# A change to a kernel

A Trainium2 kernel in raw Bass. Each change is traced through the code before it is run; then its result is given, and at the end why.

## The inputs

From the reference program:

~~~python
kernel_name = 'mk_hybrid_d1_jaxref_r8_54b01c'
~~~

The reference program's inputs, by name, type and shape:

~~~text
L0_attn_a_x: float32 [16, 256, 128]
L0_attn_a_Wq: float32 [128, 128]
L0_attn_a_bq: float32 [128]
L0_attn_a_Wk: float32 [128, 128]
L0_attn_a_bk: float32 [128]
L0_attn_a_Wv: float32 [128, 128]
L0_attn_a_bv: float32 [128]
L0_attn_a_Wo: float32 [128, 128]
L0_attn_a_bo: float32 [128]
L0_attn_b_w_attn: float32 [128, 384]
L0_attn_b_b_attn: float32 [384]
L0_attn_b_w_proj: float32 [128, 128]
L0_attn_b_b_proj: float32 [128]
L0_ffn_w_gate: int32 [384, 128]
L0_ffn_w_up: int32 [384, 128]
L0_ffn_w_down: int32 [128, 384]
~~~

## The kernel

This version passes the check below. Parts that the changes do not touch are left out, as marked.

~~~python
from contextlib import ExitStack
import concourse.bass as bass
from concourse import mybir
import numpy as np
F32 = mybir.dt.float32
BF16 = mybir.dt.bfloat16
F32R = mybir.dt.float32r
I32 = mybir.dt.int32
ALU = mybir.AluOpType
ACT = mybir.ActivationFunctionType
AX = mybir.AxisListType
B, T, D, H = 16, 256, 128, 16
HD = D // H
P = 128
TT = T // P
HIDDEN = 384
NC_H = HIDDEN // P
EPS = 1e-5
SCALE = float(np.float32(1.0) / np.sqrt(np.float32(HD)))
STACKS = 4
PARTS = 3
STACK = PARTS * PARTS * HD
SHIFTED = STACK + PARTS
MASK_ROWS = 48
MASKED = SHIFTED + MASK_ROWS
REST = P - MASK_ROWS
NEG = -1.0e30
BISECTIONS = 28
W_SCALE = float(np.float32(1.0 / 127.0))
Q = 4
SEM = 16
ITEMS = 2 * B
V_ROW = 544
NEAR = 3
GROUPS = 3
WA = dict(q=0, qs=128, k=256, ks=384, bq=512, bqs=513, bk=514, bks=515, v=516, o=644, bvc=772, bo=900)
WA_COLS = 1028
WB = dict(q=0, k=128, v=256, o=384, bq=512, bk=513, bv=514, bvc=642, bo=770)
WB_COLS = 898
CC = dict(ident=0, cos=128, sin=384, invk=640, seg=896)
CC_COLS = 1152
CO = dict(mask=0, maskT=128, key_rows=256, query_rows=512)
CO_COLS = 768
ONCE = dict(set_v=-14, ones=-7, wb=6, masks=8, wf=12, sum_bias=20, fold_bias=22, cast_masks=24, cast_weights=40)
X_REST = {1: (3, 5), 11: (5, 8), 27: (8, 12), 43: (12, 16)}
SPARE = {-16: 34, -10: 60}
SPARE_SCORES = 4
SPARE_END = 29
def x_piece(n):
    return sum(first <= n for first, end in X_REST.values()) - 1
class Places:
    pass
def allocate(nc, ctx):
    m = Places()
    def sb(name, shape, dt=F32):
        return ctx.enter_context(nc.sbuf_tensor(name, shape, dt))
    m.x = sb("x", [P, B * TT, D])
    m.x2 = sb("x2", [P, B * TT, D])
    m.wa = sb("wa", [P, WA_COLS])
    m.wb = sb("wb", [P, WB_COLS])
    m.wf_int = m.x2[:, 0:3 * NC_H, :].rearrange("p c d -> p (c d)").bitcast(I32)
    m.co = m.x2[:, 3 * NC_H:3 * NC_H + CO_COLS // D, :].rearrange("p c d -> p (c d)")
    m.wf = sb("wf", [P, 3 * HIDDEN])
    m.w_gate_up = sb("w_gate_up", [P, 2 * HIDDEN], F32R)
    m.cc = sb("cc", [P, CC_COLS])
    m.ident_b = sb("ident_b", [P, P], BF16)
    m.mask_b = sb("mask_b", [P, P], BF16)
    m.maskT_b = sb("maskT_b", [P, P], BF16)
    m.neghalf = sb("neghalf", [P, 4])
    m.one_rows = sb("one_rows", [PARTS * H, T], BF16)
    m.zero_rows = sb("zero_rows", [PARTS * H, T], BF16)
    m.mask_rows = sb("mask_rows", [MASK_ROWS, 2, T], BF16)
    m.bias = sb("out_bias", [P, 2, D])
    m.bq_scaled = sb("bq_scaled", [P, 1])
    m.qs = [sb(f"q_stack{r}", [P, H, T], BF16) for r in range(STACKS)]
    m.ks = [sb(f"k_stack{r}", [P, H, T], BF16) for r in range(STACKS)]
    m.v = [sb(f"v_ext{r}", [P, TT, V_ROW]) for r in range(STACKS)]
    m.pt = sb("probs_t", [P, GROUPS, Q, 2 * T])
    m.a_stats = sb("a_bn_out", [P, TT, 6])
# ... lines 80 to 99 left out
    m.parts = sb("qk_parts", [P, PARTS, 2, T], BF16)
    m.nm = sb("neg_shift", [P, STACKS, H, TT])
    m.nm_rest = sb("neg_shift_rest", [P, H, TT])
    m.nm_parts = sb("neg_shift_parts", [P, TT, PARTS, H], BF16)
# ... lines 104 to 124 left out
    m.banks = ctx.enter_context(nc.psum_tensor("banks", [P, 8, 512], F32))
    m.passed = {e.engine: ctx.enter_context(nc.semaphore(f"passed_{n}"))
                for n, e in (("sp", nc.sync), ("pool", nc.gpsimd), ("dve", nc.vector), ("act", nc.scalar), ("pe", nc.tensor))}
    return m
def v_windows(v, tt):
    return v[:, tt, 0:32 * H].rearrange("p (h c) -> p h c", c=32)
def v_soft(v, tt, first):
    halves = v[:, tt, 0:528].rearrange("p (g x) -> p g x", g=2)[:, :, 0:256]
    return halves.rearrange("p g (e c) -> p g e c", c=32)[:, :, :, first:first + HD]
def v_plain(v, tt):
    groups = v[:, tt, 0:V_ROW].rearrange("p (g x) -> p g x", g=Q)[:, :, 0:128]
    return groups.rearrange("p g (i c) -> p g i c", c=32)[:, :, :, 0:HD]
def is_soft(n):
    return n < B
def wait(eng, s, value):
    if value > 0:
        eng.wait_ge(s, value)
FIRST_STEP = -32
LAST_STEP = 16 * (ITEMS - 1) + 96
AT = dict(a_bn=-29, a_aggr=-28, a_rstd=-27, a_norm=-24, xT=-23, q=-21, k=-18, v=-17,
# ... lines 145 to 151 left out
PLAIN = dict(a_bn=-30, a_norm=-25, v=-16, take_v=-14, store_k=-13, load_q=-13, shift_split_plain=20, shift=22,
             load_shift=23, load_rden=61, xb=67, f_aggr=72, up1=85, hid1=89, down=92)
LATE = ("xb", "proj", "residual", "f_bn", "f_aggr", "f_rstd", "f_norm", "fxT", "gu0", "gu1", "gu2", "up0", "up1", "up2",
        "hid0", "hid1", "hid2", "down", "f_residual", "store_x")
SECOND = dict(a_bn=-17, a_aggr=-17, a_rstd=-17, a_norm=-16, xT=-15, q=-14, cos_q=-14, sin_q=-14,
              k=-13, cos_k=-13, sin_k=-13, v=-10, take_v=-9, split_q=-13, split_k=-12, store_q=-7, load_q=-5,
              store_k=-5, load_k=-2)
def turn(n, what):
    if n == 1 and what in SECOND:
        return SECOND[what]
    nearer = min(16, 4 * (n - B + 1)) if n >= B and what in LATE else 0
    at = AT[what] if is_soft(n) else PLAIN.get(what, AT[what])
    return 16 * n + at - nearer
TURNS = {what: {turn(n, what): n for n in range(ITEMS)} for what in AT}
def due(step, what):
    return TURNS[what].get(step)
def spare_products(step):
    if step in SPARE:
        return SPARE[step]
    return SPARE_SCORES if 0 <= step < SPARE_END and not any(dense_uses(step)) else 0
DENSE_USES = ("q", "k", "v", "fxT", "shift", "gu0", "gu1", "gu2", "xT", "down", "proj")
DENSE_BANKS = (5, 6, 7)
def dense_uses(step):
    for use in DENSE_USES:
        n = due(step, use)
        if n is not None and (use != "k" or is_soft(n)):
            yield use, n
def number_dense_uses():
    order = [u for step in range(FIRST_STEP, LAST_STEP) for u in dense_uses(step)]
    return {u: divmod(i, len(DENSE_BANKS)) for i, u in enumerate(order)}
def q_steps(n):
    return 4 * min(n, B) + 3 * max(n - B, 0)
def wait_apart(m, eng, s, value):
    if not isinstance(value, int):
        eng.wait_ge(s, value)
        eng.sem_inc(m.passed[eng.engine], 1)
    elif value > 0:
        eng.wait_ge(s, value)
class Programs:
    pass
def general_programs(nc, ctx, m, io):
    def sem(name):
        return ctx.enter_context(nc.semaphore(f"g_{name}"))
# ... lines 195 to 232 left out
    q_image = nc.dram_tensor("g_q_image", [5, P, T], BF16, kind="Internal").ap()
    k_image = nc.dram_tensor("g_k_image", [PARTS, P, T], BF16, kind="Internal").ap()
# ... lines 235 to 247 left out
    qs, ks, v = m.qs[0], m.ks[0], m.v[0]
    USES = ("xT", "q", "v", "shift", "proj")
    def used(b, use):
        return b * len(USES) + USES.index(use)
    def tile(x, b, tt):
        return x[:, bass.ds(b * TT + tt, 1), :].rearrange("p o d -> p (o d)")
    def batches(eng, batch):
        batch(0)
        with eng.Fori(1, B) as b:
            batch(b)
    def sp_program(sp):
        def batch(b):
# ... lines 260 to 268 left out
            for rep in range(PARTS):
                rows = slice(rep * PARTS * HD, (rep + 1) * PARTS * HD)
                sp.dma_start(qs[rows, :, :], q_rows[rep * HD:(rep + PARTS) * HD]).then_inc(stack_loaded, SEM)
                sp.dma_start(ks[rows, :, :], k_rows[0:PARTS * HD]).then_inc(stack_loaded, SEM)
            wait_apart(m, sp, dense_free, used(b, "shift") + 1)
            sp.dma_start(qs[STACK:SHIFTED, :, :], m.nmT[:, :]).then_inc(shift_rows, SEM)
            wait_apart(m, sp, f_done, b + 1)
            sp.dma_start(out_d[:, bass.ds(b * TT, TT), :], m.x2[:, bass.ds(b * TT, TT), :]).then_inc(stored, SEM)
        batches(sp, batch)
        sp.wait_ge(stored, B * SEM)
    def pool_program(pool):
        def split(b, which):
            step, done, store, each = ((q_step, q_split, q_stored, 2 * SEM), (k_step, k_split, k_stored, SEM))[which]
            qk = m.qk[:, which, :]
            wait_apart(m, pool, dense_free, used(b, "q") + 1)
            wait_apart(m, pool, store, b * each)
            pool.tensor_copy(m.parts[:, 0, which, :], qk).then_inc(step, 1)
            wait_apart(m, pool, step, b * 3 + 1)
            pool.tensor_tensor(qk, qk, m.parts[:, 0, which, :], ALU.subtract).then_inc(step, 1)
            wait_apart(m, pool, step, b * 3 + 2)
            pool.tensor_copy(m.parts[:, 1, which, :], qk).then_inc(step, 1)
            wait_apart(m, pool, step, b * 3 + 3)
            pool.tensor_tensor(m.parts[:, 2, which, :], qk, m.parts[:, 1, which, :], ALU.subtract).then_inc(done, 1)
        def batch(b):
            wait_apart(m, pool, var_ready, b * TT + TT)
# ... lines 294 to 308 left out
            pool.tensor_tensor(out[2], m.nm_rest[:, :, :], out[1], ALU.subtract).then_inc(shift_split, 1)
            wait_apart(m, pool, dense_free, b * len(USES))
            for tt in range(TT):
                pool.tensor_tensor(m.xb[:, tt, :], tile(m.x, b, tt), w[:, at["bo"]:at["bo"] + D], ALU.add)\
# ... lines 313 to 318 left out
    def dve_program(dve):
# ... lines 320 to 366 left out
        def batch(b):
            for tt in range(TT):
                dve.bn_stats(m.a_stats[:, tt, :], tile(m.x, b, tt)).then_inc(ln_stats, 1)
            wait_apart(m, dve, ln_stats, b * TT + TT)
            for tt in range(TT):
# ... lines 372 to 391 left out
            dve.tensor_tensor(m.x2[:, bass.ds(b * TT, TT), :], dense[:, 0:TT * D].rearrange("p (q d) -> p q d", q=TT),
                              m.xb[:, :, :], ALU.add).then_inc(dense_free, 1)
            wait_apart(m, dve, dense_free, (b + 1) * len(USES))
            for tt in range(TT):
                dve.bn_stats(m.f_stats[:, tt, :], tile(m.x2, b, tt)).then_inc(f_stats, 1)
            wait_apart(m, dve, f_stats, b * TT + TT)
            for tt in range(TT):
# ... lines 399 to 434 left out
    def pe_program(pe):
        def batch(b):
# ... lines 437 to 452 left out
            for h in range(H):
                wait_apart(m, pe, reduced, b * H + (h - 1))
                scores = score_banks[:, h % 2, :]
                for qt in range(TT):
# ... lines 457 to 459 left out
                    ins = pe.matmul(scores[:, first + size - P:first + size], m.ident_b[:, :], m.mask_b[:, :],
                                    start=False, stop=True, skip_group_check=True)
                ins.then_inc(scores_ready, 1)
            wait_apart(m, pe, shift_split, b + 1)
            wait_apart(m, pe, dense_free, used(b, "shift"))
            for qt in range(TT):
                ins = pe.transpose(dense_b[0:PARTS * H, 0, qt * P:(qt + 1) * P],
                                   m.nm_parts[:, qt, :, :].rearrange("p s h -> p (s h)"), m.ident_b[:, :])
            ins.then_inc(dense_full, 1)
            wait_apart(m, pe, shift_rows, (b + 1) * SEM)
            for j in range(H):
                wait_apart(m, pe, probs_ready, b * H + (j - 1))
                shifted = shifted_banks[:, j % 2, :]
                for kt in range(TT):
                    first = kt * T
                    pe.matmul(shifted[:, first:first + T - kt * P], ks[0:SHIFTED, j, kt * P:(kt + 1) * P],
                              qs[0:SHIFTED, j, kt * P:T], start=True, stop=True)
                    ins = pe.matmul(shifted[:, first:first + P], m.ident_b[:, :], m.maskT_b[:, :],
                                    start=False, stop=True, skip_group_check=True)
                ins.then_inc(shifted_ready, 1)
                if j % Q == Q - 1:
# ... lines 481 to 484 left out
                    for kt in range(TT):
                        for i in range(Q):
                            ins = pe.matmul(out_bank[32 * i:32 * i + 32, kt * P:T], v_windows(v, kt)[:, Q * g + i, :],
                                            m.pt[:, g % 2, i, kt * T:(kt + 1) * T - kt * P],
                                            start=(g == 0 and kt == 0), stop=(kt == TT - 1), skip_group_check=True)
                    ins.then_inc(pv_done, 1)
            wait_apart(m, pe, ot_ready, b + 1)
# ... lines 492 to 514 left out
    programs.sp = sp_program
# ... lines 516 to 518 left out
    programs.pe = pe_program
    return programs
def main_phase(nc, ctx, m, io):
    def sem(name):
        return ctx.enter_context(nc.semaphore(name))
# ... lines 524 to 528 left out
    x_near_loaded = sem("x_near_loaded")
    x_rest_loaded = [sem(f"x_rest_loaded{i}") for i in range(len(X_REST))]
    masks_loaded = sem("masks_loaded")
    wf_loaded = sem("wf_loaded")
    wb_loaded = sem("wb_loaded")
    ones_set = sem("ones_set")
    mask_rows_cast = sem("mask_rows_cast")
    mask_rows_loaded = sem("mask_rows_loaded")
    ones_rows = sem("ones_rows")
    consts = sem("consts")
# ... lines 539 to 558 left out
    f_high = sem("f_high")
    full = [sem(f"dense_full{i}") for i in range(len(DENSE_BANKS))]
    freed = [sem(f"dense_freed{i}") for i in range(len(DENSE_BANKS))]
    q_step = sem("q_step")
    k_step = sem("k_step")
# ... lines 564 to 594 left out
    q_image = nc.dram_tensor("q_image", [5, P, T], BF16, kind="Internal").ap()
    k_image = nc.dram_tensor("k_image", [PARTS, P, T], BF16, kind="Internal").ap()
    o_image = nc.dram_tensor("o_image", [2, Q, 4, HD, T], F32, kind="Internal").ap()
    r_image = nc.dram_tensor("r_image", [H, T], F32, kind="Internal").ap()
# ... lines 599 to 609 left out
    def bank(use, n):
        return m.banks[:, DENSE_BANKS[place[use, n][1]], :]
    def wait_filled(eng, use, n):
        turn, i = place[use, n]
        eng.wait_ge(full[i], turn + 1)
    def wait_freed(eng, use, n):
        turn, i = place[use, n]
        eng.wait_ge(freed[i], turn + 1)
    def wait_for_turn(eng, use, n):
        turn, i = place[use, n]
        wait(eng, freed[i], turn)
    def fills(ins, use, n):
        ins.then_inc(full[place[use, n][1]], 1)
    def frees(ins, use, n):
        ins.then_inc(freed[place[use, n][1]], 1)
    def q_loads(n):
        return 3 * n + max(n - B, 0)
    def weights(n):
        return (m.wa, WA) if is_soft(n) else (m.wb, WB)
    def tiles(x, n):
        b = n % B
        return x[:, b * TT:(b + 1) * TT, :]
    def home(n):
        return m.x if is_soft(n) else m.x2
    general = general_programs(nc, ctx, m, io)
    with nc.Block() as block:
        @block.sync
        def _(sp):
            def store_q(n):
                sp.wait_ge(q_split, n + 1)
                wait(sp, q_loaded, q_loads(n) * SEM)
                sp.dma_start(q_image[0:3].rearrange("s p t -> p s t"), m.parts[:, :, 0, :]).then_inc(q_stored, SEM)
                sp.dma_start(q_image[3:5].rearrange("s p t -> p s t"), m.parts[:, 0:2, 0, :]).then_inc(q_stored, SEM)
            def store_k(n):
                sp.wait_ge(k_split, n + 1)
                wait(sp, k_loaded, n * (3 * SEM))
                sp.dma_start(k_image.rearrange("s p t -> p s t"), m.parts[:, :, 1, :]).then_inc(k_stored, SEM)
            def load_q(n):
                r = n % STACKS
                sp.wait_ge(q_stored, (n + 1) * (2 * SEM))
                wait(sp, shifted_ready, (n - STACKS + 1) * H)
                for rep in range(PARTS):
                    rows = slice(rep * PARTS * HD, (rep + 1) * PARTS * HD)
                    sp.dma_start(m.qs[r][rows, :, :], q_rows[rep * HD:(rep + PARTS) * HD]).then_inc(q_loaded, SEM)
                if not is_soft(n):
                    sp.dma_start(m.qs[r][STACK:SHIFTED, :, :], m.zero_rows[:, :]).then_inc(q_loaded, SEM)
            def load_mask_rows(r, which):
                stack = (m.ks, m.qs)[which][r]
                sp.wait_ge(mask_rows_cast, 2)
                src = m.mask_rows[:, which, :].rearrange("c (o t) -> c o t", o=1).broadcast_to((MASK_ROWS, H, T))
                sp.dma_start(stack[SHIFTED:MASKED, :, :], src).then_inc(mask_rows_loaded, SEM)
            def load_k(n):
                r = n % STACKS
                sp.wait_ge(k_stored, (n + 1) * SEM)
                wait(sp, shifted_ready, (n - STACKS + 1) * H)
                for rep in range(PARTS):
                    rows = slice(rep * PARTS * HD, (rep + 1) * PARTS * HD)
                    sp.dma_start(m.ks[r][rows, :, :], k_rows[0:PARTS * HD]).then_inc(k_loaded, SEM)
            def load_shift(n):
                wait_freed(sp, "shift", n)
                sp.dma_start(m.qs[n % STACKS][STACK:SHIFTED, :, :], m.nmT[:, :]).then_inc(shift_rows, SEM)
            def store_out(n):
                sp.wait_ge(ot_ready, n + 1)
                wait(sp, oc_loaded, n * (2 * SEM))
                wait(sp, den_loaded, n * (2 * SEM))
                for g in range(2):
                    sp.dma_start(o_image[g].rearrange("i c d t -> (i c d) t"), m.ot[:, g, :])\
                      .then_inc(ot_stored, SEM)
            def load_out(n):
                sp.wait_ge(ot_stored, (n + 1) * (2 * SEM))
                wait(sp, rden_ready, n)
                for c in range(2):
                    src = o_image[:, :, 2 + c, 0, :].rearrange("g i (s t) -> (g i) s t", t=32)
                    sp.dma_start(m.den[64 * c:64 * c + 64, :], src).then_inc(den_loaded, SEM)
                wait(sp, ocn_ready, n)
                for c in range(2):
                    src = o_image[:, :, c, :, :].rearrange("g i d t -> (g i) d t")
                    sp.dma_start(m.oc[64 * c:64 * c + 64, :], src).then_inc(oc_loaded, SEM)
            def store_rden(n):
                sp.wait_ge(rden_ready, n + 1)
                wait(sp, rden_loaded, n * SEM)
                sp.dma_start(r_image.rearrange("h (s t) -> (h s) t", t=32), m.rden_c[:, :]).then_inc(rden_stored, SEM)
            def load_rden(n):
                sp.wait_ge(rden_stored, (n + 1) * SEM)
                wait(sp, ocn_ready, n)
                src = r_image.rearrange("h (o t) -> h o t", o=1).broadcast_to((H, HD, T))
                sp.dma_start(m.rden[:, :], src).then_inc(rden_loaded, SEM)
            def store_x(n):
                wait_freed(sp, "down", n)
                sp.dma_start(tiles(out_d, n), tiles(m.x2, n)).then_inc(out_stored, SEM)
# ... lines 700 to 705 left out
            for step in range(FIRST_STEP, LAST_STEP):
                if step == ONCE["ones"]:
                    sp.wait_ge(ones_set, 2)
                    for r in range(STACKS):
                        sp.dma_start(m.ks[r][STACK:SHIFTED, :, :], m.one_rows[:, :]).then_inc(ones_rows, SEM)
                if step in X_REST:
                    first, end = X_REST[step]
                    sp.dma_start(m.x[:, first * TT:end * TT, :], x_d[:, first * TT:end * TT, :])\
                      .then_inc(x_rest_loaded[x_piece(first)], SEM)
                if step == ONCE["wb"]:
                    sp.dma_start(m.wb[:, :], io["wb"]).then_inc(wb_loaded, SEM)
# ... lines 717 to 741 left out
                n, j = divmod(step - 3 * H, H)
                if 0 <= n < 2 * STACKS and j == 9:
                    load_mask_rows(*divmod(n, 2))
            sp.wait_ge(flag_step, 3)
# ... lines 746 to 751 left out
        def _(pool):
            def rstd_a(n):
                pool.wait_ge(a_eps, n + 1)
                wait(pool, a_xhat, n * TT)
                pool.tensor_tensor(m.a_rstd[:, :], m.a_ve[:, :], m.neghalf[:, 0:TT], ALU.pow).then_inc(a_rstd, 1)
                pool.tensor_scalar(m.a_neg[:, :], m.a_mv[:, :, 0], -1.0, None, ALU.mult).then_inc(a_rstd, 1)
                pool.wait_ge(a_rstd, 2 * n + 2)
                pool.tensor_tensor(m.a_bias[:, :], m.a_neg[:, :], m.a_rstd[:, :], ALU.mult).then_inc(a_bias, 1)
            def rstd_f(n):
                pool.wait_ge(f_eps, n + 1)
                wait(pool, f_xhat, n * TT)
                pool.tensor_tensor(m.f_rstd[:, :], m.f_ve[:, :], m.neghalf[:, 0:TT], ALU.pow).then_inc(f_rstd, 1)
                pool.tensor_scalar(m.f_neg[:, :], m.f_mv[:, :, 0], -1.0, None, ALU.mult).then_inc(f_rstd, 1)
                pool.wait_ge(f_rstd, 2 * n + 2)
                pool.tensor_tensor(m.f_bias[:, :], m.f_neg[:, :], m.f_rstd[:, :], ALU.mult).then_inc(f_bias, 1)
            def split(n, which):
                step, done, stored, each = ((q_step, q_split, q_stored, 2 * SEM), (k_step, k_split, k_stored, SEM))[which]
                base = q_steps(n)
                qk = m.qk[:, which, :]
                high, middle, low = (m.parts[:, s, which, :] for s in range(PARTS))
                wait_freed(pool, "k" if which and is_soft(n) else "q", n)
                if is_soft(n):
                    pool.tensor_tensor(qk, m.tc[:, which, :], m.ts[:, which, :], ALU.add).then_inc(step, 1)
                    base += 1
                    pool.wait_ge(step, base)
# ... lines 777 to 784 left out
            def split_shift(n):
# ... lines 786 to 789 left out
                if n > 0:
                    wait_filled(pool, "shift", n - 1)
                nm = m.nm[:, n % STACKS, :, :]
                out = [m.nm_parts[:, :, s, :].rearrange("p q h -> p h q") for s in range(PARTS)]
                pool.tensor_copy(out[0], nm).then_inc(shift_step, 1)
# ... lines 795 to 800 left out
            def note_excess(n):
                pool.wait_ge(tau_step, (n - B) * 3 + 3)
                pool.tensor_tensor(m.excess[:, n - B, :, :], m.z8[:, n % 2, :, :, 7], m.nm[:, n % STACKS, :, :], ALU.add)\
                    .then_inc(excess_ready, 1)
            def add_bias(n):
                if n == 0:
                    pool.wait_ge(bias_ready, 2)
                else:
                    wait_freed(pool, "proj", n - 1)
                kind = 0 if is_soft(n) else 1
                for tt in range(TT):
                    pool.tensor_tensor(m.xb[:, tt, :], tiles(m.x, n)[:, tt, :], m.bias[:, kind, :], ALU.add)\
                        .then_inc(xb_ready, 1)
            def normalise(n):
                pool.wait_ge(oc_loaded, (n + 1) * (2 * SEM))
                pool.wait_ge(rden_loaded, (n + 1) * SEM)
                if n > 0:
                    wait_filled(pool, "proj", n - 1)
                pool.tensor_tensor(m.ocn[:, :], m.oc[:, :], m.rden[:, :], ALU.mult).then_inc(ocn_ready, 1)
            def hidden(n, c):
                wait_freed(pool, f"gu{c}", n)
                if n > 0:
                    wait_filled(pool, "down", n - 1)
                k = (n * NC_H + c) % 3
                pool.tensor_tensor(m.hid[:, c, :], m.t1[:, k, :], m.g05[:, k, :], ALU.mult).then_inc(hid_ready, 1)
            def clear_v(n):
                pool.wait_ge(pv_done, (n - STACKS + 1) * Q)
                pool.memset(m.v[n % STACKS][:, :, :], 0.0).then_inc(v_cleared, 1)
            def set_v(r):
                pool.memset(m.v[r][:, :, :], 0.0).then_inc(v_set, 1)
                pool.wait_ge(v_set, 2 * r + 1)
                for tt in range(TT):
                    ins = pool.memset(v_soft(m.v[r], tt, 16), 1.0)
                ins.then_inc(v_set, 1)
# ... lines 835 to 873 left out
        def _(dve):
            def stats_a(n):
                if n == 0:
                    dve.wait_ge(x_loaded, SEM)
                elif n < NEAR:
                    dve.wait_ge(x_near_loaded, SEM)
                elif is_soft(n):
                    dve.wait_ge(x_rest_loaded[x_piece(n)], SEM)
                else:
                    wait_freed(dve, "down", n - B)
                for tt in range(TT):
                    dve.bn_stats(m.a_stats[:, tt, :], tiles(m.x, n)[:, tt, :]).then_inc(a_stats, 1)
            def aggregate_a(n):
                wait(dve, a_bias, n)
                dve.wait_ge(a_stats, n * TT + TT)
                for tt in range(TT):
                    dve.bn_aggr(m.a_mv[:, tt, :], m.a_stats[:, tt, :]).then_inc(a_var, 1)
                dve.wait_ge(a_var, n * TT + TT)
                dve.tensor_scalar(m.a_ve[:, :], m.a_mv[:, :, 1], EPS, None, ALU.add).then_inc(a_eps, 1)
            def stats_f(n):
                wait_freed(dve, "proj", n)
                for tt in range(TT):
                    dve.bn_stats(m.f_stats[:, tt, :], tiles(home(n), n)[:, tt, :]).then_inc(f_stats, 1)
            def aggregate_f(n):
                wait(dve, f_bias, n)
                dve.wait_ge(f_stats, n * TT + TT)
                for tt in range(TT):
                    dve.bn_aggr(m.f_mv[:, tt, :], m.f_stats[:, tt, :]).then_inc(f_var, 1)
                dve.wait_ge(f_var, n * TT + TT)
                dve.tensor_scalar(m.f_ve[:, :], m.f_mv[:, :, 1], EPS, None, ALU.add).then_inc(f_eps, 1)
            def rope_cos(n, which, use):
                wait(dve, (q_split, k_split)[which], n)
                if n == 0:
                    dve.wait_ge(rope_loaded, SEM)
                    dve.wait_ge(wqk_loaded, SEM)
                wait_filled(dve, use, n)
                bias = WA["b" + use]
                dve.scalar_tensor_tensor(m.tc[:, which, :], bank(use, n)[:, 0:T], m.wa[:, bias:bias + 1],
                                         m.cc[:, CC["cos"]:CC["cos"] + T], ALU.add, ALU.mult)
            def rope_sin(n, which, use):
                wait_filled(dve, use, n)
                bias = WA["b" + use + "s"]
                frees(dve.scalar_tensor_tensor(m.ts[:, which, :], bank(use, n)[:, T:2 * T], m.wa[:, bias:bias + 1],
                                               m.cc[:, CC["sin"]:CC["sin"] + T], ALU.add, ALU.mult), use, n)
            def reduce_head(n, h):
                dve.wait_ge(scores_ready, n * H + (h + 1))
                scores = score_banks[:, h % 2, :]
                if is_soft(n):
                    dve.tensor_reduce(m.nm[:, n % STACKS, h, :], scores.rearrange("p (q k) -> p q k", q=TT), AX.X,
                                      ALU.max, negate=True).then_inc(reduced, 1)
                else:
                    if h == 0:
                        wait(dve, excess_ready, n - B - 1)
                    dve.max(m.z8[:, n % 2, h, 0, :], scores[:, 0:P])
                    dve.max(m.z8[:, n % 2, h, 1, :], scores[:, P:P + T]).then_inc(reduced, 1)
            def tau(n):
                b = n - B
# ... lines 931 to 942 left out
            def invert(n):
                dve.wait_ge(den_loaded, (n + 1) * (2 * SEM))
                wait(dve, rden_stored, n * SEM)
                dve.reciprocal(m.rden_c[:, :], m.den[:, :]).then_inc(rden_ready, 1)
            def residual(n):
                wait_filled(dve, "proj", n)
                dve.wait_ge(xb_ready, n * TT + TT)
                frees(dve.tensor_tensor(tiles(home(n), n), bank("proj", n)[:, 0:TT * D].rearrange("p (q d) -> p q d", q=TT),
                                        m.xb[:, :, :], ALU.add), "proj", n)
            def take_fx_low(n):
                dve.wait_ge(f_high, n + 1)
                if n > 0:
                    wait_filled(dve, "gu2", n - 1)
                frees(dve.tensor_tensor(m.f_low[:, :], bank("fxT", n)[:, 0:T], m.f_high[:, :].bitcast(F32), ALU.subtract),
                      "fxT", n)
            def up_times(n, c):
                use = f"gu{c}"
                turn = n * NC_H + c
                dve.wait_ge(gate_read, turn + 1)
                wait(dve, hid_ready, turn - 2)
                frees(dve.scalar_tensor_tensor(m.t1[:, turn % 3, :], m.th[:, turn % 3, :], 1.0, bank(use, n)[:, T:2 * T],
                                               ALU.add, ALU.mult), use, n)
            def residual_f(n):
                wait_filled(dve, "down", n)
                x = tiles(home(n), n)
                frees(dve.tensor_tensor(x, bank("down", n)[:, 0:TT * D].rearrange("p (q d) -> p q d", q=TT), x, ALU.add),
                      "down", n)
            def cast_masks():
                dve.wait_ge(masks_loaded, 2 * SEM)
                dve.tensor_copy(m.mask_b[:, :], m.co[:, CO["mask"]:CO["mask"] + P])
                dve.tensor_copy(m.maskT_b[:, :], m.co[:, CO["maskT"]:CO["maskT"] + P]).then_inc(casts, 1)
                dve.wait_ge(wb_loaded, SEM)
                dve.tensor_scalar(m.bq_scaled[:, :], m.wb[:, WB["bq"]:WB["bq"] + 1], SCALE, None,
                                  ALU.mult).then_inc(bq_ready, 1)
            def cast_weights():
                for which, name in enumerate(("key_rows", "query_rows")):
                    dve.tensor_copy(m.mask_rows[:, which, :], m.co[0:MASK_ROWS, CO[name]:CO[name] + T])\
                       .then_inc(mask_rows_cast, 1)
                dve.wait_ge(wf_loaded, SEM)
                dve.tensor_copy(m.w_gate_up[:, :], m.wf_int[:, 0:2 * HIDDEN]).then_inc(dequantised, 1)
                dve.tensor_scalar(m.wf[:, :], m.wf_int[:, :], W_SCALE, None, ALU.mult).then_inc(dequantised, 1)
            def fold_bias():
                dve.wait_ge(bias_summed, 1)
                dve.tensor_tensor(m.bias[:, 0, :], out_bank[:, 0:D], m.wa[:, WA["bo"]:WA["bo"] + D],
                                  ALU.add).then_inc(bias_ready, 1)
                dve.tensor_tensor(m.bias[:, 1, :], out_bank[:, D:2 * D], m.wb[:, WB["bo"]:WB["bo"] + D],
                                  ALU.add).then_inc(bias_ready, 1)
            for step in range(FIRST_STEP, LAST_STEP):
# ... lines 991 to 993 left out
                if step == AT["a_aggr"] + 1:
                    dve.wait_ge(ident_loaded, SEM)
                    dve.tensor_copy(m.ident_b[:, :], ident).then_inc(ident_cast, 1)
                if step == ONCE["cast_masks"]:
                    cast_masks()
# ... lines 999 to 1044 left out
        def _(act):
            def take_xT(n):
                wait_filled(act, "xT", n)
                if n > 0:
                    wait_filled(act, "v", n - 1)
                frees(act.copy(m.a_xT[:, :], bank("xT", n)[:, 0:T]), "xT", n)
            def take_qk(n):
                wait(act, q_split, n)
                wait(act, k_split, n)
                if n == B:
                    act.wait_ge(bq_ready, 1)
                wait_filled(act, "q", n)
                act.activation(m.qk[:, 0, :], bank("q", n)[:, 0:T], ACT.Identity, bias=m.bq_scaled[:, :], scale=SCALE)
                frees(act.activation(m.qk[:, 1, :], bank("q", n)[:, T:2 * T], ACT.Identity,
                                     bias=m.wb[:, WB["bk"]:WB["bk"] + 1], scale=1.0), "q", n)
            def norm_a(n):
                act.wait_ge(a_bias, n + 1)
                if n > 0:
                    wait_filled(act, "xT", n - 1)
                for tt in range(TT):
                    act.activation(m.a_xhat[:, tt, :], tiles(m.x, n)[:, tt, :], ACT.Identity, bias=m.a_bias[:, tt:tt + 1],
                                   scale=m.a_rstd[:, tt:tt + 1]).then_inc(a_xhat, 1)
            def norm_f(n):
                act.wait_ge(f_bias, n + 1)
                if n > 0:
                    wait_filled(act, "fxT", n - 1)
                for tt in range(TT):
                    act.activation(m.f_xhat[:, tt, :], tiles(home(n), n)[:, tt, :], ACT.Identity, bias=m.f_bias[:, tt:tt + 1],
                                   scale=m.f_rstd[:, tt:tt + 1]).then_inc(f_xhat, 1)
            def take_v(n):
                wait(act, pv_done, (n - STACKS + 1) * Q)
                if n < STACKS:
                    act.wait_ge(v_set, 2 * n + 2)
                if B <= n < B + STACKS:
                    act.wait_ge(v_cleared, n - B + 1)
                wait_filled(act, "v", n)
                v = m.v[n % STACKS]
                for tt in range(TT):
                    src = bank("v", n)[:, tt * D:(tt + 1) * D]
                    if is_soft(n):
                        ins = act.copy(v_soft(v, tt, 0), src.rearrange("p (g e d) -> p g e d", g=2, d=HD))
                    else:
                        ins = act.copy(v_plain(v, tt), src.rearrange("p (g i d) -> p g i d", g=Q, d=HD))
                frees(ins, "v", n)
            def take_shift(n):
                wait(act, shift_rows, n * SEM)
                wait_filled(act, "shift", n)
                rows = bank("shift", n)[0:PARTS * H, :].bitcast(BF16)
                frees(act.copy(m.nmT[:, :], rows[:, 0:T]), "shift", n)
            def probs(n, j):
                g, i = divmod(j, Q)
                wait(act, pv_done, n * Q + g + 1 - GROUPS)
                act.wait_ge(shifted_ready, n * H + j + 1)
                size = 2 * T if is_soft(n) else T + P
                act.activation(m.pt[:, (n * Q + g) % GROUPS, i, 0:size], shifted_banks[:, j % 2, 0:size],
                               ACT.Exp if is_soft(n) else ACT.Relu,
                               scale=SCALE if is_soft(n) else 1.0).then_inc(probs_ready, 1)
            def take_out(n):
                act.wait_ge(pv_done, n * Q + Q)
                if is_soft(n):
                    wait(act, ot_stored, n * (2 * SEM))
                    act.copy(m.ot[:, :, :], out_bank.rearrange("p (g t) -> p g t", g=2)).then_inc(ot_ready, 1)
                else:
                    if n >= B + 2:
                        wait_filled(act, "proj", n - 2)
                    act.copy(m.ob[:, n % 2, :], out_bank[:, 0:T]).then_inc(ot_ready, 1)
            def take_fxT(n):
                wait_filled(act, "fxT", n)
                if n > 0:
                    wait_filled(act, "gu2", n - 1)
                act.copy(m.f_high[:, :], bank("fxT", n)[:, 0:T]).then_inc(f_high, 1)
            def gate(n, c):
                turn = n * NC_H + c
                wait(act, hid_ready, turn - 2)
                wait_filled(act, f"gu{c}", n)
                src = bank(f"gu{c}", n)[:, 0:T]
                act.activation(m.th[:, turn % 3, :], src, ACT.Tanh, scale=0.5 * W_SCALE)
                act.activation(m.g05[:, turn % 3, :], src, ACT.Copy, scale=0.5 * W_SCALE * W_SCALE).then_inc(gate_read, 1)
            for step in range(FIRST_STEP, LAST_STEP):
                if (n := due(step, "take_out")) is not None:
# ... lines 1125 to 1151 left out
        def _(pe):
            def transpose_x(n):
                pe.wait_ge(a_xhat, n * TT + TT)
                if n == 0:
                    pe.wait_ge(ident_loaded, SEM)
                wait_for_turn(pe, "xT", n)
                for tt in range(TT):
                    ins = pe.transpose(bank("xT", n)[:, tt * P:(tt + 1) * P], m.a_xhat[:, tt, :], ident)
                fills(ins, "xT", n)
            def project(n, use):
# ... lines 1162 to 1169 left out
                names = (use, use + "s") if is_soft(n) else ("q", "k")
                for i, name in enumerate(names):
                    ins = pe.matmul(bank(use, n)[:, i * T:(i + 1) * T], w[:, at[name]:at[name] + P], m.a_xT[:, :],
                                    start=True, stop=True)
                fills(ins, use, n)
            def project_v(n):
                w, at = weights(n)
                if n == 0:
                    pe.wait_ge(wvo_loaded, SEM)
                wait_for_turn(pe, "v", n)
                for tt in range(TT):
                    ins = pe.matmul(bank("v", n)[:, tt * D:(tt + 1) * D], m.a_xT[:, tt * P:(tt + 1) * P],
                                    w[:, at["v"]:at["v"] + D], start=True, stop=True)
                fills(ins, "v", n)
            def transpose_shift(n):
                pe.wait_ge(shift_split, n + 1)
                wait_for_turn(pe, "shift", n)
                rows = bank("shift", n)[0:PARTS * H, :].bitcast(BF16)
                for qt in range(TT):
                    ins = pe.transpose(rows[:, qt * P:(qt + 1) * P],
                                       m.nm_parts[:, qt, :, :].rearrange("p s h -> p (s h)"), m.ident_b[:, :])
                fills(ins, "shift", n)
            def project_out(n):
                w, at = weights(n)
                if is_soft(n):
                    pe.wait_ge(ocn_ready, n + 1)
                else:
                    pe.wait_ge(ot_ready, n + 1)
                src = m.ocn if is_soft(n) else m.ob[:, n % 2, :]
                wait_for_turn(pe, "proj", n)
                for tt in range(TT):
                    ins = pe.matmul(bank("proj", n)[:, tt * D:(tt + 1) * D], src[:, tt * P:(tt + 1) * P],
                                    w[:, at["o"]:at["o"] + D], start=True, stop=True)
                fills(ins, "proj", n)
            def transpose_fx(n):
                pe.wait_ge(f_xhat, n * TT + TT)
                wait_for_turn(pe, "fxT", n)
                for tt in range(TT):
                    ins = pe.transpose(bank("fxT", n)[:, tt * P:(tt + 1) * P], m.f_xhat[:, tt, :], ident)
                fills(ins, "fxT", n)
            def gate_and_up(n, c):
                use = f"gu{c}"
                if n == 0:
                    pe.wait_ge(dequantised, 2)
                if c == 0:
                    wait_freed(pe, "fxT", n)
                wait_for_turn(pe, use, n)
                for at, w in ((0, gate_w), (T, up_w)):
                    out = bank(use, n)[:, at:at + T]
                    pe.matmul(out, w[:, c * P:(c + 1) * P], m.f_high[:, :], start=True, stop=False)
                    ins = pe.matmul(out, w[:, c * P:(c + 1) * P], m.f_low[:, :], start=False, stop=True)
                fills(ins, use, n)
            def down(n):
                pe.wait_ge(hid_ready, n * NC_H + NC_H)
                wait_for_turn(pe, "down", n)
                for tt in range(TT):
                    for c in range(NC_H):
                        ins = pe.matmul(bank("down", n)[:, tt * D:(tt + 1) * D], m.hid[:, c, tt * P:(tt + 1) * P],
                                        down_w[:, c * D:(c + 1) * D], start=(c == 0), stop=(c == NC_H - 1))
                fills(ins, "down", n)
            def blocks(scores, size):
                return scores.rearrange("p (t x) -> p t x", t=TT)[:, :, 0:size]
            def twice(mask, size):
                return mask[:, 0:size].rearrange("p (o k) -> p o k", o=1).broadcast_to((P, TT, size))
            def pass1(n, h):
                r = n % STACKS
                qs, ks = m.qs[r], m.ks[r]
                if h == 0:
                    pe.wait_ge(q_loaded, q_loads(n + 1) * SEM)
                    pe.wait_ge(k_loaded, (n + 1) * (3 * SEM))
                if n == B and h == 0:
                    pe.wait_ge(mask_rows_loaded, 2 * STACKS * SEM)
                wait(pe, reduced, n * H + (h - 1))
                scores = score_banks[:, h % 2, :]
                if is_soft(n):
                    for qt in range(TT):
                        ins = pe.matmul(scores[:, qt * T:(qt + 1) * T], qs[0:STACK, h, qt * P:(qt + 1) * P],
                                        ks[0:STACK, h, :], start=True, stop=True)
                else:
                    pe.matmul(scores[:, 0:P], qs[0:MASKED, h, 0:P], ks[0:MASKED, h, 0:P],
                              start=True, stop=True, skip_group_check=True)
                    pe.matmul(scores[:, P:T], qs[0:STACK, h, P:T], ks[0:STACK, h, 0:P],
                              start=False, stop=True, skip_group_check=True)
                    pe.matmul(scores[:, T:T + P], qs[0:MASKED, h, P:T], ks[0:MASKED, h, P:T],
                              start=False, stop=True, skip_group_check=True)
                    ins = pe.matmul(blocks(scores, REST), m.ident_b[:, :], twice(m.mask_b, REST),
                                    start=False, stop=True, skip_group_check=True)
                ins.then_inc(scores_ready, 1)
            def pass2(n, j):
                r = n % STACKS
                qs, ks = m.qs[r], m.ks[r]
                if n == 0 and j == 0:
                    pe.wait_ge(ones_rows, STACKS * SEM)
                if j == 0:
                    pe.wait_ge(shift_rows, (n + 1) * SEM)
                wait(pe, probs_ready, n * H + (j - 1))
                shifted = shifted_banks[:, j % 2, :]
                if is_soft(n):
                    for kt in range(TT):
                        ins = pe.matmul(shifted[:, kt * T:(kt + 1) * T], ks[0:SHIFTED, j, kt * P:(kt + 1) * P],
                                        qs[0:SHIFTED, j, :], start=True, stop=True)
                else:
                    pe.matmul(shifted[:, 0:P], ks[0:MASKED, j, 0:P], qs[0:MASKED, j, 0:P],
                              start=True, stop=True, skip_group_check=True)
                    pe.matmul(shifted[:, P:T], ks[0:SHIFTED, j, 0:P], qs[0:SHIFTED, j, P:T],
                              start=False, stop=True, skip_group_check=True)
                    pe.matmul(shifted[:, T:T + P], ks[0:MASKED, j, P:T], qs[0:MASKED, j, P:T],
                              start=False, stop=True, skip_group_check=True)
                    ins = pe.matmul(blocks(shifted, REST), m.ident_b[:, :], twice(m.maskT_b, REST),
                                    start=False, stop=True, skip_group_check=True)
                ins.then_inc(shifted_ready, 1)
            def pv(n, g):
                pe.wait_ge(probs_ready, n * H + Q * g + Q)
                if g == 0:
                    wait(pe, ot_ready, n)
                v = m.v[n % STACKS]
                for kt in range(TT):
                    skip = 0 if is_soft(n) else kt * P
                    at = (g % 2) * T if is_soft(n) else 0
                    for i in range(Q):
                        ins = pe.matmul(out_bank[32 * i:32 * i + 32, at + skip:at + T],
                                        v_windows(v, kt)[:, Q * g + i, :],
                                        m.pt[:, (n * Q + g) % GROUPS, i, kt * T:(kt + 1) * T - skip],
                                        start=(g == 0 and kt == 0), stop=(kt == TT - 1), skip_group_check=True)
                ins.then_inc(pv_done, 1)
            def spare():
                pe.matmul(shifted_banks[:, 1, 0:T], m.ident_b[:, :], twice(m.ident_b, P), start=True, stop=True)
            def sum_bias():
                pe.wait_ge(wvo_loaded, SEM)
                pe.matmul(out_bank[:, 0:D], m.wa[:, WA["bvc"]:WA["bvc"] + D], m.wa[:, WA["o"]:WA["o"] + D],
                          start=True, stop=True)
                pe.wait_ge(wb_loaded, SEM)
                pe.matmul(out_bank[:, D:2 * D], m.wb[:, WB["bvc"]:WB["bvc"] + D], m.wb[:, WB["o"]:WB["o"] + D],
                          start=True, stop=True).then_inc(bias_summed, 1)
            pe.wait_ge(ident_cast, 1)
            for step in range(FIRST_STEP, LAST_STEP):
                n, h = divmod(step, H)
                if 0 <= n < ITEMS:
                    if step == 16 * B:
                        pe.wait_ge(casts, 1)
                    pass1(n, h)
                if step == ONCE["sum_bias"]:
                    sum_bias()
                for use, n in dense_uses(step):
                    if use == "xT":
# ... lines 1315 to 1319 left out
                    elif use == "shift":
                        transpose_shift(n)
                    elif use == "proj":
                        project_out(n)
                    elif use == "fxT":
                        transpose_fx(n)
                    elif use == "down":
                        down(n)
                    else:
                        gate_and_up(n, int(use[2:]))
                for i in range(spare_products(step)):
                    spare()
                n, j = divmod(step - AT["pass2"], H)
                if 0 <= n < ITEMS:
                    pass2(n, j)
                n, g = divmod(step - AT["pv"], H)
                if 0 <= n < B and g % Q == 0:
                    if n == 0 and g == 0:
                        pe.wait_ge(bias_ready, 2)
                    pv(n, g // Q)
                n, g = divmod(step - AT["pv_pairs"], H)
                if B <= n < ITEMS and g % (2 * Q) == 0:
                    pv(n, g // Q)
                    pv(n, g // Q + 1)
                if step == 16 * ITEMS + 50:
                    pe.wait_ge(flag_step, 2)
                    pe.matmul(m.banks[0:1, 0, 0:1], m.flag[:, :], m.one_col[:, :], start=True, stop=True)                      .then_inc(counted, 1)
            pe.wait_ge(flag_step, 3)
            redo = pe.value_load(m.redo[0:1, 0:1], min_val=0, max_val=1)
            with pe.If(redo > 0):
                pe.wait_ge(main_done, 1)
                general.pe(pe)
def stack_kernel(nc, io):
    with ExitStack() as ctx:
        m = allocate(nc, ctx)
        main_phase(nc, ctx, m, io)
def shape_constants():
    f32 = np.float32
    c = np.zeros((P, CC_COLS + CO_COLS), f32)
    once = c[:, CC_COLS:]
    c[:, CC["ident"]:CC["ident"] + P] = np.eye(P, dtype=f32)
    inv = f32(1.0) / f32(10000.0) ** (np.arange(0, HD, 2, dtype=f32) / f32(HD))
    freqs = np.arange(T, dtype=f32)[:, None] * inv[None, :]
    emb = np.concatenate([freqs, freqs], axis=-1)
    cos, sin = np.cos(emb).astype(f32).T, np.sin(emb).astype(f32).T
    sign = np.where(np.arange(HD) % 2 == 0, f32(-1.0), f32(1.0))[:, None]
    c[:, CC["cos"]:CC["cos"] + T] = np.repeat(cos, H, axis=0)
    c[:, CC["sin"]:CC["sin"] + T] = np.repeat(sin * sign, H, axis=0)
    q, k = np.arange(P)[:, None], np.arange(P)[None, :]
    once[:, CO["mask"]:CO["mask"] + P] = np.where(k > q, f32(NEG), f32(0.0))
    once[:, CO["maskT"]:CO["maskT"] + P] = np.where(q > k, f32(NEG), f32(0.0))
    c[:, CC["invk"]:CC["invk"] + 256] = np.tile(f32(1.0) / np.arange(1, 9, dtype=f32), 32)
    row, col = np.arange(MASK_ROWS)[:, None] + REST, np.arange(T)[None, :] % P
    once[0:MASK_ROWS, CO["key_rows"]:CO["key_rows"] + T] = col == row
    once[0:MASK_ROWS, CO["query_rows"]:CO["query_rows"] + T] = np.where(col < row, f32(NEG), f32(0.0))
    c[:, CC["seg"]:CC["seg"] + 256] = np.tile(np.arange(8) > 0, 32)
    return c
def kernel(**inputs):
    import concourse.bacc as _bacc
    from concourse.bass_utils import run_bass_kernel_spmd as _run
    a = {n: np.asarray(v) for n, v in inputs.items()}
    dm = np.arange(D).reshape(H, HD).T.reshape(-1)
    dms = np.arange(D).reshape(H, HD)[:, np.arange(HD) ^ 1].T.reshape(-1)
    soft_rows = np.arange(D)
    plain_rows = np.arange(D).reshape(Q, Q, HD).transpose(1, 0, 2).reshape(-1)
    def spread(v):
        return np.broadcast_to(v, (P, D))
    def columns(v):
        return np.broadcast_to(v[:, None], (P, D))
    wa = np.concatenate([
        a["L0_attn_a_Wq"].T[:, dm], a["L0_attn_a_Wq"].T[:, dms], a["L0_attn_a_Wk"].T[:, dm],
        a["L0_attn_a_Wk"].T[:, dms], a["L0_attn_a_bq"][dm, None], a["L0_attn_a_bq"][dms, None],
        a["L0_attn_a_bk"][dm, None], a["L0_attn_a_bk"][dms, None], a["L0_attn_a_Wv"].T, a["L0_attn_a_Wo"].T[soft_rows],
        columns(a["L0_attn_a_bv"][soft_rows]), spread(a["L0_attn_a_bo"])], axis=1)
    wat, bat = a["L0_attn_b_w_attn"], a["L0_attn_b_b_attn"]
    wb = np.concatenate([
        wat[:, 0:D][:, dm], wat[:, D:2 * D][:, dm], wat[:, 2 * D:], a["L0_attn_b_w_proj"][plain_rows],
        bat[0:D][dm, None], bat[D:2 * D][dm, None], spread(bat[2 * D:]), columns(bat[2 * D:][plain_rows]),
        spread(a["L0_attn_b_b_proj"])], axis=1)
    wf = np.concatenate([
        a["L0_ffn_w_gate"].T, a["L0_ffn_w_up"].T,
        a["L0_ffn_w_down"].T.reshape(NC_H, P, D).transpose(1, 0, 2).reshape(P, HIDDEN)], axis=1)
    arrays = {"x": a["L0_attn_a_x"], "wa": wa, "wb": wb, "wf": wf, "consts": shape_constants()}
    arrays = {n: np.ascontiguousarray(v) for n, v in arrays.items()}
    nc = _bacc.Bacc("TRN2", target_bir_lowering=False, num_devices=1)
    io = {n: nc.dram_tensor(n + "_in", v.shape, mybir.dt.from_np(v.dtype), kind="ExternalInput").ap()
          for n, v in arrays.items()}
    io["out"] = nc.dram_tensor("out_0", (B, T, D), F32, kind="ExternalOutput").ap()
    stack_kernel(nc, io)
    r = _run(nc, [{n + "_in": v for n, v in arrays.items()}], core_ids=[0])
    return r.results[0]["out_0"]
~~~

## The check

Each version is built for the chip and then run in the instruction-level simulator with its race detector on. The run must end, and the outputs must be finite and agree with the reference within bounds. A version can fail by a data race, a semaphore race, a deadlock, NaN or inf, wrong values, a read of memory that it has not written, or a refusal by the build. The simulator fills memory that was never written with NaN and refuses most reads of bytes that still belong to an earlier tile.

## Change 1, to the kernel above

~~~diff
--- before.py
+++ after.py
@@ -21,9 +21,10 @@
 PARTS = 3
 STACK = PARTS * PARTS * HD
 SHIFTED = STACK + PARTS
-MASK_ROWS = 48
+MASK_ROWS = 53
 MASKED = SHIFTED + MASK_ROWS
-REST = P - MASK_ROWS
+REST = P - 2 * MASK_ROWS
+MASK_PIECES = ((0, 48), (48, MASK_ROWS))
 NEG = -1.0e30
 BISECTIONS = 28
 W_SCALE = float(np.float32(1.0 / 127.0))
@@ -656,8 +657,10 @@
             def load_mask_rows(r, which):
                 stack = (m.ks, m.qs)[which][r]
                 sp.wait_ge(mask_rows_cast, 2)
-                src = m.mask_rows[:, which, :].rearrange("c (o t) -> c o t", o=1).broadcast_to((MASK_ROWS, H, T))
-                sp.dma_start(stack[SHIFTED:MASKED, :, :], src).then_inc(mask_rows_loaded, SEM)
+                for first, end in MASK_PIECES:
+                    rows = m.mask_rows[first:end, which, :].rearrange("c (o t) -> c o t", o=1)
+                    sp.dma_start(stack[SHIFTED + first:SHIFTED + end, :, :], rows.broadcast_to((end - first, H, T)))\
+                      .then_inc(mask_rows_loaded, SEM)
             def load_k(n):
                 r = n % STACKS
                 sp.wait_ge(k_stored, (n + 1) * SEM)
@@ -1238,7 +1241,7 @@
                     pe.wait_ge(q_loaded, q_loads(n + 1) * SEM)
                     pe.wait_ge(k_loaded, (n + 1) * (3 * SEM))
                 if n == B and h == 0:
-                    pe.wait_ge(mask_rows_loaded, 2 * STACKS * SEM)
+                    pe.wait_ge(mask_rows_loaded, 2 * STACKS * len(MASK_PIECES) * SEM)
                 wait(pe, reduced, n * H + (h - 1))
                 scores = score_banks[:, h % 2, :]
                 if is_soft(n):
@@ -1353,6 +1356,15 @@
     with ExitStack() as ctx:
         m = allocate(nc, ctx)
         main_phase(nc, ctx, m, io)
+def causal_rows():
+    f32 = np.float32
+    keys, queries = np.zeros((MASK_ROWS, P), f32), np.zeros((MASK_ROWS, P), f32)
+    for row in range(MASK_ROWS):
+        first = REST + 2 * row
+        keys[row, first], keys[row, first + 1] = f32(2.0 ** -43), f32(2.0 ** 43)
+        queries[row, 0:first] = f32(-2.0 ** 83)
+        queries[row, first] = f32(-2.0 ** -3)
+    return keys, queries
 def shape_constants():
     f32 = np.float32
     c = np.zeros((P, CC_COLS + CO_COLS), f32)
@@ -1369,9 +1381,9 @@
     once[:, CO["mask"]:CO["mask"] + P] = np.where(k > q, f32(NEG), f32(0.0))
     once[:, CO["maskT"]:CO["maskT"] + P] = np.where(q > k, f32(NEG), f32(0.0))
     c[:, CC["invk"]:CC["invk"] + 256] = np.tile(f32(1.0) / np.arange(1, 9, dtype=f32), 32)
-    row, col = np.arange(MASK_ROWS)[:, None] + REST, np.arange(T)[None, :] % P
-    once[0:MASK_ROWS, CO["key_rows"]:CO["key_rows"] + T] = col == row
-    once[0:MASK_ROWS, CO["query_rows"]:CO["query_rows"] + T] = np.where(col < row, f32(NEG), f32(0.0))
+    key_rows, query_rows = causal_rows()
+    once[0:MASK_ROWS, CO["key_rows"]:CO["key_rows"] + T] = np.tile(key_rows, TT)
+    once[0:MASK_ROWS, CO["query_rows"]:CO["query_rows"] + T] = np.tile(query_rows, TT)
     c[:, CC["seg"]:CC["seg"] + 256] = np.tile(np.arange(8) > 0, 32)
     return c
 def kernel(**inputs):
~~~

### Trace

1. The diff by hunk.
   - Constants: `MASK_ROWS` goes 48 to 53, so `MASKED` = 75 + 53 = 128, `REST` = 128 - 106 = 22, and `MASK_PIECES` = ((0,48),(48,53)). This resizes `m.mask_rows` and every slice that uses `MASKED` or `REST`.
   - `load_mask_rows`: one DMA per piece into `m.ks[r]` or `m.qs[r]`, each incrementing `mask_rows_loaded` by 16.
   - `pass1`: the wait on `mask_rows_loaded` is scaled by `len(MASK_PIECES)`.
   - New host function `causal_rows`.
   - `shape_constants`: `key_rows` and `query_rows` in the constants come from `causal_rows`.

2. Shapes. `STACK` = 3*3*8 = 72 and `SHIFTED` = 75. `m.qs` and `m.ks` have 128 partitions, so `stack[SHIFTED + first:SHIFTED + end]` is 75:123 and then 123:128. Both are in bounds, disjoint and complete. `m.mask_rows` is `[53, 2, T]`: it has more partitions but the same bytes per partition, so space does not grow. The cast reads `m.co[0:MASK_ROWS, ...]` at 53 partitions starting at 0, legal for VectorE. The destination starts 75 and 123 are DMA destinations, not engine operands, so no engine start rule touches them. Each DMA destination element is named once; the source is a broadcast, which the Trainium skill's DMA page allows.

3. Who writes the five extra rows of `m.co`? The constant array has all P rows, and `once[0:MASK_ROWS, ...]` fills 53 of them. The DMA into `m.co` under `masks_loaded` is in left-out lines, which the diff does not change; `cast_masks` waits for `2 * SEM` on it, and the cast of the rows follows on the same queue. Both casts increment `mask_rows_cast`, and the sync engine does `sp.wait_ge(mask_rows_cast, 2)` before either piece. That covers all 53 rows in both halves.

4. Semaphore count. `divmod(step - 48, 16)` with `j == 9` fires for n = 0..7 at steps 57, 73, ..., 169, with `divmod(n, 2)` giving (0,0), (0,1), (1,0), ..., (3,1). Eight calls times two DMAs times 16 gives 256. The new wait is 2*4*2*16 = 256. Could a partial set satisfy it? No: 256 is the full total, and each DMA contributes at most 16. The last call is issued at step 169, before item B needs it at step 256, and no new wait precedes it in the sync queue. So there is no deadlock here.

5. Does the wider load overlap a reader or writer? `load_q` writes rows 0:72 and, for plain items, 72:75. `load_k` writes 0:72, `load_shift` 72:75, and the ones rows 72:75. The soft `pass1` reads 0:72 and the soft `pass2` reads 0:75. Rows 75:128 are touched only by the mask loads until `pass1(B, 0)`, which waits first. `pass2` of plain items comes later in the PE program. The general program's printed reads use `0:SHIFTED`. Nothing races.

6. Matmul legality. Contraction over `0:MASKED` now uses 128 partitions, the array's full height. `blocks(scores, REST)` gives columns 0:22 and 256:278 of the one bank, 44 columns; `twice(m.mask_b, REST)` gives the same [P, 2, 22]. The first matmul has `start=True`, so by the PSUM page it clears the bank's written bits; 0:128, 128:256 and 256:384 are then each written fresh, and 0:22 and 256:278 accumulate. All the columns accumulated into were written before.

7. Mask values. Row r has first = 22 + 2r; the last, r = 52, has 126 and 127. Every key 22..127 belongs to exactly one row. Take first = 22:
   - query below 22: key 22 gets -2^83 * 2^-43 = -2^40, key 23 gets -2^83 * 2^43 = -2^126;
   - query 22: key 22 gets -2^-3 * 2^-43 = -2^-46, key 23 gets -2^-3 * 2^43 = -2^40;
   - query above 22: zero for both.
   
   Thus key 22 is masked for q < 22 and key 23 for q <= 22, which is causal. The allowed diagonal at 22 receives only -2^-46, far below the tolerance on scores of ordinary size. All values are powers of two inside bf16's range, so the casts are exact.

8. Keys 0..21 in `pass1`: `mask_b` columns 0:22 put -1e30 where k > q. Together with step 7 the 128-key block is complete, and the same holds for the second diagonal block because `np.tile(..., TT)` repeats the rows. In `pass2` partitions are keys and columns queries; `maskT_b` columns 0:22 mask queries 0..21 for all larger keys. Queries 22 and up can only have masked keys above 22, which the rows handle.

9. Overflow? In `pass2` the two masks overlap for keys at least 22 and queries below 22: -2^126 - 1e30 is about -8.5e37, inside fp32's roughly 3.4e38. Only one row is nonzero per key, so 2^126 terms never add. `Relu` turns them to 0. No inf arises in the matmul.

10. The eight values handed to `tau`: would eight times -2^126 overflow a running sum? `dve.max` on `scores[:, 0:P]` keeps the eight largest. For q = 0 there is one valid score, and the even keys 22, 24, ..., 126 give 53 entries near -2^40, larger than both -1e30 and -2^126. So z8 holds one score and seven values of -2^40. At q = 6 there are seven scores and one -2^40; from q = 7 on all eight are scores. The other half, `scores[:, P:P + T]`, has at least 128 valid keys per query. Hence -2^126 never reaches z8, and eight times -2^40 is only 2^43.

11. Is -2^40 (about -1.1e12) deep enough in place of -1e30? `tau` itself is partly left out. A sparsemax threshold from ordinary scores lies within one of the largest score, and prefix means containing -2^40 are enormously negative, so they cannot win. `note_excess` adds `z8[..., 7]` to the negated threshold; with -2^40 it remains strongly negative. In `pass2`, -2^40 plus the shift is negative and `Relu` gives 0. The result is the same as with -1e30.

12. Stale shift rows in `pass1`: rows 72:75 of `qs` are zeroed by `m.zero_rows` for plain items and counted in `q_loads` (3n + max(n - B, 0)). `ks` there holds ones. Unchanged rows 72:75 add zero, and `load_shift` waits for the transposed shift, which follows the scores.

13. Weighing: the riskiest new access is the contraction over partitions 123:128, filled only by the new second DMA. `pe.wait_ge(mask_rows_loaded, 2 * STACKS * len(MASK_PIECES) * SEM)` at 256 closes it. The riskiest arithmetic, -2^126 in the top-eight sum, is closed by the 53 even keys at -2^40. The forecast is a pass; the residual doubt lies in the unseen `tau`.

Verdict before the run: it passes the check (chance of passing: 90 in 100).

### Result

The version passed the check. It also gave the right result on a Trainium2 chip.

## Why change 1 passed

A near version produced NaN or inf:

~~~text
NonfiniteError: banks has 4681 nonfinite elements, 28.570556640625%
~~~

From that version to this one (the hunks that bear on the fault; 5 others are left out):

~~~diff
--- before.py
+++ after.py
@@ -22,9 +22,9 @@
 STACK = PARTS * PARTS * HD
 SHIFTED = STACK + PARTS
-MASK_ROWS = 48
+MASK_ROWS = 53
 MASKED = SHIFTED + MASK_ROWS
+REST = P - 2 * MASK_ROWS
+MASK_PIECES = ((0, 48), (48, MASK_ROWS))
 NEG = -1.0e30
-FAR = -2.0 ** 100
-NEAR_KEYS = 9
 BISECTIONS = 28
 W_SCALE = float(np.float32(1.0 / 127.0))
@@ -1352,22 +1360,9 @@
     f32 = np.float32
     keys, queries = np.zeros((MASK_ROWS, P), f32), np.zeros((MASK_ROWS, P), f32)
-    def power(e):
-        return f32(2.0) ** f32(e)
-    row = 0
-    for first in range(1, NEAR_KEYS, 2):
-        keys[row, first], keys[row, first + 1] = power(-43), power(43)
-        queries[row, 0:first] = -power(83)
-        queries[row, first] = -power(-3)
-        row += 1
-    keys[row, NEAR_KEYS:] = 1.0
-    queries[row, 0:NEAR_KEYS - 1] = FAR
-    row += 1
-    for first in range(NEAR_KEYS, P, 3):
-        for c, e in enumerate((-83, 21, 125)[0:P - first]):
-            keys[row, first + c] = power(e)
-        queries[row, NEAR_KEYS - 1:first] = -power(127)
-        for c, e in enumerate((23, -81)[0:P - 1 - first]):
-            queries[row, first + c] = -power(e)
-        row += 1
+    for row in range(MASK_ROWS):
+        first = REST + 2 * row
+        keys[row, first], keys[row, first + 1] = f32(2.0 ** -43), f32(2.0 ** 43)
+        queries[row, 0:first] = f32(-2.0 ** 83)
+        queries[row, first] = f32(-2.0 ** -3)
     return keys, queries
 def shape_constants():
~~~

The place where it could most easily break is the range of the mask products. `first = REST + 2 * row` gives each key from 22 to 127 one row, so only one mask term is nonzero per score. Its largest size is 2^83 * 2^43 = 2^126, about 8.5e37, from `queries[row, 0:first] = f32(-2.0 ** 83)`. Adding -1e30 in `pass2` stays below fp32's limit of about 3.4e38. This rule is fp32 range, read from the code.

From key 9 on, the near version gave up to three keys to a row: `enumerate((-83, 21, 125)...)` against `-power(127)`. The products are -2^44, -2^148 and -2^252, and the last two overflow. At the query `first`, -2^23 * 2^125 = -2^148 overflows as well.

Over one 128 by 128 block, the second key overflows for `first - 8` queries in 40 rows, 2380 in all. The third overflows for `first - 7` queries in 39 rows, 2301 in all. The total is 4681, the message's count, and 4681/16384 is its 28.5706 percent. The message names `banks`; the block is likely the first diagonal score block. Two keys to a row, with exponents 83 and 43, keep every product finite.

The trace in hindsight. The forecast was right. Step 9 decided it: it bounded -2^126 - 1e30 and noted that only one row is nonzero per key. Step 7 supplied the products, and these also bound `pass1`. The counts 256, 53 even keys and 128 contraction rows recount correctly. 

Step 3 relied on left-out lines for the load of `m.co`, and step 11 partly guessed at `tau`, which is left out. The pass settles for the tested inputs that -2^40 is deep enough and that the mask load is complete.

To carry over. When a causal mask is packed into products of scaled rows, multiply every query factor by every key factor of its row, the unwanted pairs included, and check that each product and sum stays finite in fp32.
